# A change to a kernel

A Trainium2 kernel in raw Bass. Each change is traced through the code before it is run; then its result is given, and at the end why.

## The inputs

The reference program's inputs, by name, type and shape:

~~~text
x: float32 [32, 100, 128]
ctx_1024: float32 [32, 1444, 128]
mask_Bx1xSxS2_ik1: int32 [32, 1, 100, 1444]
mask_BxSxS2_ik1: int32 [32, 100, 1444]
mask_B_ik0: int32 [32]
g_xattn: float32 [4]
g_ffn: float32 [4]
L0_xattn_Wq: float32 [128, 128]
L0_xattn_bq: float32 [128]
L0_xattn_Wk: float32 [128, 128]
L0_xattn_bk: float32 [128]
L0_xattn_Wv: float32 [128, 128]
L0_xattn_bv: float32 [128]
L0_xattn_Wo: float32 [128, 128]
L0_xattn_bo: float32 [128]
L0_ffn_router_w: float32 [8, 128]
L0_ffn_rg: float32 [8, 128, 512]
L0_ffn_ru: float32 [8, 128, 512]
L0_ffn_rd: float32 [8, 512, 128]
L0_ffn_sg: float32 [128, 1024]
L0_ffn_su: float32 [128, 1024]
L0_ffn_sd: float32 [1024, 128]
L1_xattn_W_v: float32 [8, 8]
L1_xattn_W_o: float32 [128, 128]
L1_ffn_gw: float32 [128, 32]
L1_ffn_gb: float32 [32]
L1_ffn_w1: float32 [32, 128, 64]
L1_ffn_b1: float32 [32, 64]
L1_ffn_w3: float32 [32, 128, 64]
L1_ffn_b3: float32 [32, 64]
L1_ffn_w2: float32 [32, 64, 128]
L1_ffn_b2: float32 [32, 128]
L1_ffn_sw1: float32 [128, 128]
L1_ffn_sb1: float32 [128]
L1_ffn_sw3: float32 [128, 128]
L1_ffn_sb3: float32 [128]
L1_ffn_sw2: float32 [128, 128]
L1_ffn_sb2: float32 [128]
L2_xattn_Wq: float32 [128, 128]
L2_xattn_bq: float32 [128]
L2_xattn_Wk: float32 [128, 128]
L2_xattn_bk: float32 [128]
L2_xattn_Wv: float32 [128, 128]
L2_xattn_bv: float32 [128]
L2_xattn_ln_gamma: float32 [128]
L2_xattn_ln_beta: float32 [128]
L2_ffn_router_w: float32 [8, 128]
L2_ffn_gate_w: float32 [8, 352, 128]
L2_ffn_up_w: float32 [8, 352, 128]
L2_ffn_down_w: float32 [8, 128, 352]
L3_xattn_Wq: float32 [128, 128]
L3_xattn_Wk: float32 [128, 128]
L3_xattn_Wv: float32 [128, 128]
L3_xattn_Wo: float32 [128, 128]
L3_ffn_W_r: float32 [128, 128]
L3_ffn_W_k: float32 [128, 128]
L3_ffn_W_v: float32 [128, 128]
L3_ffn_mu_r: float32 [128]
L3_ffn_mu_k: float32 [128]
~~~

## The kernel

This version passes the check below. Parts that the changes do not touch are left out, as marked.

~~~python
import numpy as np
from contextlib import ExitStack
import concourse.bass as bass
from concourse import mybir
F32 = mybir.dt.float32
F32R = mybir.dt.float32r
BF16 = mybir.dt.bfloat16
I32 = mybir.dt.int32
ALU = mybir.AluOpType
ACT = mybir.ActivationFunctionType
AX = mybir.AxisListType
B = 32
S = 100
D = 128
KEYS = 1444
HEADS = 16
DK = D // HEADS
GROUPS = 4
HALF = HEADS // 2
KT = -(-KEYS // D)
# ... lines 21 to 23 left out
NCH = len(CHUNKS)
BLK = 4
TOK = BLK * S
NBLK = B // BLK
FAR = -1.0e30
def bc(ap, axis, n):
    ap = ap.unsqueeze(axis)
    shape = list(ap.shape)
    shape[axis] = n
    return ap.broadcast_to(shape)
# ... lines 34 to 37 left out
class Memory:
# ... lines 39 to 41 left out
    def sb(self, name, shape, dt=F32):
        return self.ctx.enter_context(self.nc.sbuf_tensor(f"{self.prefix}_{name}", shape, dt))
    def ps(self, name, shape, dt=F32):
        return self.ctx.enter_context(self.nc.psum_tensor(f"{self.prefix}_{name}", shape, dt))
# ... lines 46 to 81 left out
def layernorm_transposed(nc, name, x, xnT, ident):
    with ExitStack() as ctx:
        m = Memory(nc, ctx, name)
        st = m.sb("stats", [S, B, 6])
        mean = m.sb("mean", [S, B])
        rstd = m.sb("rstd", [S, B])
        tmp = m.sb("tmp", [S, 4, B])
        xn = m.sb("xn", [S, 2, BLK, D])
# ... lines 90 to 93 left out
        xn_ready = m.sem("xn_ready")
        turned = m.sem("turned")
        stored = m.sem("stored")
# ... lines 97 to 100 left out
            def step(ins):
                steps[0] += 1
                ins.then_inc(dve_step, 1)
                dve.wait_ge(dve_step, steps[0])
# ... lines 105 to 137 left out
RING = 3
LEAD = 16
def attention_phase(nc, name, x, xnT, ident, w, dram, scale, gate, mask=None, lens=None):
    with ExitStack() as ctx:
# ... lines 142 to 158 left out
        ones_row = sb("ones_row", [1, S])
        ctxT = sb("ctxT", [D, 2, KT * D])
        kf = sb("kf", [D, KEYS])
        khi = sb("khi", [D, KEYS], F32R)
        klo = sb("klo", [D, KEYS], F32R)
        stack = sb("stack", [D, 2, GROUPS, KEYS], F32R)
# ... lines 165 to 168 left out
        mx = sb("mx", [S, 2, HALF, NCH])
        nm = sb("nm", [S, 2, HALF])
        nmsp = sb("nmsp", [S, 2, 32], F32R)
# ... lines 172 to 176 left out
        mean, rstd, tmp = sb("mean", [S, B]), sb("rstd", [S, B]), sb("tmp", [S, 4, B])
        xn = sb("xn", [S, 2, BLK, D])
# ... lines 179 to 184 left out
        if mask is not None:
# ... lines 186 to 190 left out
            identb = sb("identb", [D, D], BF16)
# ... lines 192 to 196 left out
        if lens is not None:
# ... lines 198 to 200 left out
            vl = sb("vl", [D, B])
            alive = sb("alive", [D, B])
            keyno = sb("keyno", [D, KT])
            kbias = sb("kbias", [D, B, KT])
# ... lines 205 to 209 left out
        p_turn = [p_pv, p_mx[RING - 1]]
        passed = {e: sem("passed_" + e) for e in ("sp", "pool", "act", "dve", "pe")}
        kv_in, weights_in, pad_ready = sem("kv_in"), sem("weights_in"), sem("pad_ready")
        consts_ready = sem("consts_ready")
# ... lines 214 to 217 left out
        klo_ready = sem("klo_ready")
        ones_ready = sem("ones_ready")
        qs_ready = sem("qs_ready")
        ql_ready = sem("ql_ready")
        qblk_ready = sem("qblk_ready")
# ... lines 223 to 229 left out
        xn_ready, turned, stored = sem("xn_ready"), sem("turned"), sem("stored")
        if mask is not None:
            maskq_in, maskt_in = sem("maskq_in"), sem("maskt_in")
            maskq_ready, gone_ready, pen_ready = sem("maskq_ready"), sem("gone_ready"), sem("pen_ready")
            nneg_ready, em_ready = sem("nneg_ready"), sem("em_ready")
        if lens is not None:
            penq_ready = sem("penq_ready")
        block = ctx.enter_context(nc.Block())
        KV_LOADED, LOADED = 16 * len(kv_loads), 16 * len(loads)
# ... lines 239 to 244 stand in the diff
            turns[job] = len(turns)
# ... lines 246 to 256 stand in the diff
            if g == NEG_FIRST:
                take(mx_turn, ("neg", 0))
        for b in range(B):
            for u in range(UNITS):
                g = UNITS * b + u + LEAD
                if g < UNITS * B:
                    take(mx_turn, ("max", 2 * g))
                take(sc_turn, ("exp", UNITS * b + u))
                if b > 0:
                    for at, job in ((OUT_AT, "out"), (CONCAT_AT, "concat"), (WO_AT, "wo")):
                        if u == at:
                            take(mx_turn, (job, b - 1))
# ... lines 269 to 290 left out
        def full(eng, *job):
            if job in mx_turn:
                eng.wait_ge(mx_full, mx_turn[job] + 1)
            else:
                eng.wait_ge(sc_full, sc_turn[job] + 1)
        def taken(eng, *job):
            if job in mx_turn:
                eng.wait_ge(mx_free, mx_turn[job] + 1)
            else:
                eng.wait_ge(sc_free, sc_turn[job] + 1)
# ... lines 301 to 304 left out
        def _(sp):
# ... lines 306 to 318 left out
            def maskq_load(b):
                if mask is not None:
                    wait_some(sp, maskq_ready, b)
                    sp.dma_start(mq_i[:, :], mask[0][b]).then_inc(maskq_in, 16)
            def maskt_load(b):
                if mask is not None:
                    wait_some(sp, gone_ready, b)
                    sp.dma_start(mt_i[:, :], mask[1][b]).then_inc(maskt_in, 16)
# ... lines 327 to 351 left out
        def _(pool):
            pool.memset(ctxT[:, :, KEYS:KT * D], 0.0).then_inc(pad_ready, 1)
# ... lines 354 to 363 stand in the diff
                taken(pool, "k12", b)
                pool.tensor_tensor(klo[:, :], kf[:, :], khi[:, :].bitcast(F32), ALU.subtract).then_inc(klo_ready, 1)
            def q_low(b):
                pool.wait_ge(qs_ready, b + 1)
                pool.wait_ge(klo_ready, b + 1)
                pool.tensor_tensor(qs[64:96, :, :], qf[64:96, :, :], qs[64:96, :, :].bitcast(F32),
                                   ALU.subtract).then_inc(ql_ready, 1)
            def q_spread(b, h):
# ... lines 372 to 379 left out
                ins.then_inc(qblk_ready, 1)
            def neg_spread(b, h):
                pool.wait_ge(qblk_ready, min(2 * B, 2 * b + 3 + (h if b + 1 < B else 0)))
                if mask is not None:
                    pool.wait_ge(gone_ready, min(B, b + 1 + h))
                taken(pool, "neg", 2 * b + h)
# ... lines 386 to 388 left out
            def gone_keys(b):
                if mask is None:
# ... lines 391 to 394 left out
                    full(pool, "u", b - 2)
                apart(pool, passed["pool"])
# ... lines 397 to 407 stand in the diff
            neg_spread(0, 0)
            for b in range(B):
# ... lines 410 to 413 left out
                if b + 2 < B:
                    k_low(b + 2)
# ... lines 416 to 420 left out
        def _(act):
            def k_evac(job, b):
                o, n = (0, 1) if job == "k0" else (CHUNKS[1][0], 2)
                full(act, job, b)
                if job == "k0" and b > 0:
                    act.wait_ge(klo_ready, b)
                    for h in range(2):
                        act.wait_ge(stack_in[(b - 1) % 2][h], ((b - 1) // 2 + 1) * 96)
                size = CHUNKS[0][1] if n == 1 else CHUNKS[1][1]
                src = p_slot(job, b)[:, 0:n, 0:size]
                for i, dst in enumerate((kf, khi)):
                    dst_ = dst[:, o:o + n * size].rearrange("p (n c) -> p n c", n=n)
                    if bk is not None:
                        ins = act.activation(dst_, src, ACT.Identity, bias=bk[:, 0:1])
                    else:
                        ins = act.activation(dst_, src, ACT.Copy)
                ins.then_inc(sc_free, 1)
            def q_round(b):
                taken(act, "q", b)
                wait_some(act, qblk_ready, 2 * b)
                act.activation(qs[:, :, :], qf[:, :, :], ACT.Copy).then_inc(qs_ready, 1)
# ... lines 442 to 453 left out
            def pv_evac(b, h):
# ... lines 455 to 457 left out
                act.activation(osb[:, h, :], p_pv[:, 0:2 * S], ACT.Copy).then_inc(pv_out, 1)
            def exps(b, u):
# ... lines 460 to 466 left out
                if lens is not None:
                    apart(act, passed["act"])
                    act.activation(out_, in_, ACT.Exp, bias=kbias[0:rows, b:b + 1, kt], scale=scale).then_inc(sc_free, 1)
                else:
                    act.activation(out_, in_, ACT.Exp, scale=scale).then_inc(sc_free, 1)
            def pen_make(b):
                if mask is None:
                    return
                act.wait_ge(gone_ready, b + 1)
                if b >= 2:
                    full(act, "exp", UNITS * (b - 1) - 1)
                act.activation(pen[:, b % 2, :, :], gone[:, b % 2, :, :], ACT.Copy, scale=FAR).then_inc(pen_ready, 1)
            def em_make(b, h):
                if mask is None:
                    return
                act.wait_ge(nneg_ready, 2 * b + h + 1)
# ... lines 483 to 499 stand in the diff
            k_evac("k0", 1)
            k_evac("k12", 1)
            q_round(1)
# ... lines 503 to 528 left out
        def _(dve):
            steps = {"at": 0}
            def step(ins):
                steps["at"] += 1
                ins.then_inc(dve_step, 1)
                dve.wait_ge(dve_step, steps["at"])
            for b in range(B):
                steps["at"] += 1
# ... lines 537 to 563 stand in the diff
                src = p_ring("q", b)[0:96, 0:GROUPS * S].rearrange("p (g s) -> p g s", g=GROUPS)
                if bq is not None:
# ... lines 566 to 571 stand in the diff
                if mask is not None:
                    dve.wait_ge(maskq_in, b * 16 + 16)
                    nc.vector.tensor_scalar(mqf[:, b % 2, :], mq_i[:, :], 0.0, None,
                                            ALU.not_equal).then_inc(maskq_ready, 1)
                if lens is not None:
                    nc.vector.tensor_scalar(penq[:, b % 2, :], iota_q[:, :], vl[0:S, b:b + 1],
                                            -1.0e6 / scale, ALU.is_ge, ALU.mult).then_inc(penq_ready, 1)
# ... lines 579 to 602 left out
            def negate_max(b, h):
# ... lines 604 to 609 left out
                nc.vector.tensor_tensor(nmsp[:, h, HEADS + HALF * h:HEADS + HALF * h + HALF], nm[:, h, :],
                                        hi.bitcast(F32), ALU.subtract).then_inc(negm_ready, 1)
# ... lines 612 to 624 left out
            def u_copy(b):
                full(dve, "u", b)
                wait_some(dve, norm_ready, b - 1)
                nc.vector.tensor_copy(usb[:, b % 2, :, :].rearrange("p h d -> p (h d)"),
                                      p_ring("u", b)[0:S, 0:HEADS * 9]).then_inc(mx_free, 1)
            def normalise(b):
# ... lines 631 to 636 left out
                turned = p_ring("out", b)[0:S, :].rearrange("p (a t c) -> p a t c", a=2, c=32)
# ... lines 638 to 660 left out
                else:
                    nc.vector.tensor_copy(ctsb[:, :], src).then_inc(mx_free, 1)
            def update_x(b):
# ... lines 664 to 676 stand in the diff
                    neg_copy(0, 0)
            for b in range(B):
                for u in range(UNITS):
# ... lines 680 to 703 left out
        def _(pe):
            def ring(*job):
                wait_some(pe, mx_free, mx_turn[job] - RING + 1)
# ... lines 707 to 718 left out
            def v_proj(job, b):
                to = slot(job, b)
                for i in range(8 if job == "v01" else 4):
                    o = (i + (0 if job == "v01" else 8)) * D
                    ins = pe.matmul(to[:, i // 4, i % 4 * D:(i % 4 + 1) * D], ctxT[:, b % 2, o:o + D], wv[:, :],
                                    start=True, stop=True)
                ins.then_inc(sc_full, 1)
            def q_proj(b):
                to = ring("q", b)
                for g in range(GROUPS):
                    ins = pe.matmul(to[0:96, g * S:(g + 1) * S], wq[:, g, :], xnT[:, b * S:(b + 1) * S],
                                    start=True, stop=True)
                ins.then_inc(mx_full, 1)
            def u_proj(b):
                to = ring("u", b)
                taken(pe, "v2", b)
                pe.wait_ge(gone_ready, b + 1)
                for t in range(KT):
                    r = D if t < KT - 1 else LAST
                    ins = pe.matmul(to[0:S, 0:HEADS * 9].rearrange("p (h d) -> p h d", h=HEADS),
                                    gone[0:r, b % 2, t, :], v_aug[0:r, b % 2, t, :, 0:9],
                                    start=(t == 0), stop=(t == KT - 1))
                ins.then_inc(mx_full, 1)
# ... lines 742 to 802 left out
            def out_proj(b):
                to = ring("wo", b)
                taken(pe, "concat", b)
                ins = pe.matmul(to[0:S, 0:D], ctsb[:, :], wo[:, :], start=True, stop=bo is None)
                if bo is not None:
                    ins = pe.matmul(to[0:S, 0:D], ones_row[:, :], bo[:, :], start=False, stop=True)
                ins.then_inc(mx_full, 1)
# ... lines 810 to 834 stand in the diff
                    k_proj("k12", 1)
                if g == Q_FIRST:
                    q_proj(1)
# ... lines 838 to 883 left out
PACKED = 3
LEFT = 4 * S - PACKED * D
# ... lines 886 to 889 left out
def packed_attention_phase(nc, name, x, xnT, ident, w, dram, scale, gate, lens=None):
    with ExitStack() as ctx:
# ... lines 892 to 908 left out
        ones_row = sb("ones_row", [1, S])
        ctxT = sb("ctxT", [D, 2, KT * D])
        kf = sb("kf", [D, KEYS])
        khi = sb("khi", [D, KEYS], F32R)
        klo = sb("klo", [D, KEYS], F32R)
        stack = sb("stack", [D, 2, GROUPS, KEYS], F32R)
# ... lines 915 to 918 left out
        qleft = sb("qleft", [96, GROUPS * 5 * LEFT], F32R)
        mx = sb("mx", [D, 2, 2 * PACKED + 1, NCH])
        nm = sb("nm", [D, 2, 2 * PACKED + 1])
        nmsp = sb("nmsp", [D, 2, 32], F32R)
# ... lines 923 to 927 left out
        mean, rstd, tmp = sb("mean", [S, B]), sb("rstd", [S, B]), sb("tmp", [S, 4, B])
        xn = sb("xn", [S, 2, BLK, D])
# ... lines 930 to 934 left out
        if lens is not None:
# ... lines 936 to 938 left out
            vl = sb("vl", [D, B])
            alive = sb("alive", [D, B])
            keyno = sb("keyno", [D, KT])
            kbias = sb("kbias", [D, B, KT])
# ... lines 943 to 947 left out
        p_turn = [p_pv, p_mx[RING - 1]]
        passed = {e: sem("passed_" + e) for e in ("sp", "pool", "act", "dve", "pe")}
        kv_in, weights_in, pad_ready = sem("kv_in"), sem("weights_in"), sem("pad_ready")
        consts_ready = sem("consts_ready")
# ... lines 952 to 955 left out
        klo_ready = sem("klo_ready")
        ones_ready = sem("ones_ready")
        qs_ready = sem("qs_ready")
        ql_ready = sem("ql_ready")
        qblk_ready = sem("qblk_ready")
        qleft_ready, negm_ready = sem("qleft_ready"), sem("negm_ready")
# ... lines 962 to 967 left out
        xn_ready, turned, stored = sem("xn_ready"), sem("turned"), sem("stored")
        if lens is not None:
            penq_ready = sem("penq_ready")
        block = ctx.enter_context(nc.Block())
        KV_LOADED, LOADED = 16 * len(kv_loads), 16 * len(loads)
# ... lines 973 to 978 stand in the diff
            turns[job] = len(turns)
        for job in (("k0", 0), ("k12", 0), ("v01", 0), ("v2", 0)):
            take(sc_turn, job)
        take(mx_turn, ("q", 0))
# ... lines 983 to 1039 left out
        def taken(eng, *job):
            if job in mx_turn:
                eng.wait_ge(mx_free, mx_turn[job] + 1)
            else:
                eng.wait_ge(sc_free, sc_turn[job] + 1)
# ... lines 1045 to 1048 left out
        def _(sp):
            def stack_load(b, h):
                sp.wait_ge(klo_ready, b + 1)
# ... lines 1052 to 1079 left out
        @block.gpsimd
        def _(pool):
            pool.memset(ctxT[:, :, KEYS:KT * D], 0.0).then_inc(pad_ready, 1)
# ... lines 1083 to 1092 stand in the diff
                taken(pool, "k12", b)
                pool.tensor_tensor(klo[:, :], kf[:, :], khi[:, :].bitcast(F32), ALU.subtract).then_inc(klo_ready, 1)
            def q_low(b):
                pool.wait_ge(qs_ready, b + 1)
                pool.wait_ge(klo_ready, b + 1)
                pool.tensor_tensor(qs[64:96, :, :], qf[64:96, :, :], qs[64:96, :, :].bitcast(F32),
                                   ALU.subtract).then_inc(ql_ready, 1)
            def q_spread(b, h):
# ... lines 1101 to 1108 left out
                ins.then_inc(qblk_ready, 1)
            def q_left(b):
                if b > 0:
                    full(pool, "left", b - 1, NCH - 1)
                to = qleft[:, :].rearrange("p (g n) -> p g n", g=GROUPS)[:, :, 0:LEFT]
                pool.tensor_tensor(to, qs[:, :, S - LEFT:S].bitcast(F32), bc(bc(blk[0:96, 3], 1, GROUPS), 2, LEFT),
                                   ALU.mult).then_inc(qleft_ready, 1)
            def neg_spread(b, h):
                pool.wait_ge(qblk_ready, min(2 * B, 2 * b + 3 + (h if b + 1 < B else 0)))
                taken(pool, "neg", 2 * b + h)
# ... lines 1119 to 1121 left out
                                   bc(bc(nsb[96:128, :], 1, PACKED), 1, 2),
                                   bc(blk[96:128, at:at + 2 * PACKED].rearrange("p (g j) -> p g j", g=2), 3, D), ALU.mult)
                pool.tensor_tensor(to[:, :, PACKED * D:4 * S],
# ... lines 1125 to 1135 stand in the diff
            neg_spread(0, 0)
            for b in range(B):
                if b + 1 < B:
# ... lines 1139 to 1141 left out
                if b + 2 < B:
                    k_low(b + 2)
# ... lines 1144 to 1148 left out
        def _(act):
            def k_evac(job, b):
                o, n = (0, 1) if job == "k0" else (CHUNKS[1][0], 2)
                full(act, job, b)
                if job == "k0" and b > 0:
                    act.wait_ge(klo_ready, b)
                    for h in range(2):
                        act.wait_ge(stack_in[(b - 1) % 2][h], ((b - 1) // 2 + 1) * 96)
                size = CHUNKS[0][1] if n == 1 else CHUNKS[1][1]
                src = p_slot(job, b)[:, 0:n, 0:size]
                for i, dst in enumerate((kf, khi)):
                    dst_ = dst[:, o:o + n * size].rearrange("p (n c) -> p n c", n=n)
                    if bk is not None:
                        ins = act.activation(dst_, src, ACT.Identity, bias=bk[:, 0:1])
                    else:
                        ins = act.activation(dst_, src, ACT.Copy)
                ins.then_inc(sc_free, 1)
            def q_round(b):
                taken(act, "q", b)
                wait_some(act, qblk_ready, 2 * b)
                wait_some(act, qleft_ready, b)
                act.activation(qs[:, :, :], qf[:, :, :], ACT.Copy).then_inc(qs_ready, 1)
# ... lines 1171 to 1180 left out
            def pv_evac(b, h):
# ... lines 1182 to 1184 left out
                act.activation(osb[:, h, :], p_pv[:, 0:2 * S], ACT.Copy).then_inc(pv_out, 1)
            def exps(b, u):
# ... lines 1187 to 1192 left out
                in_ = p_slot("exp", at)[0:rows, :, 0:4 * S]
                if lens is not None:
                    apart(act, passed["act"])
# ... lines 1196 to 1212 stand in the diff
            k_evac("k12", 1)
            q_round(1)
            for b in range(B):
                for u in range(UNITS):
# ... lines 1217 to 1220 left out
                    if u == Q_AT + 2 and b + 2 < B:
                        q_round(b + 2)
# ... lines 1223 to 1229 left out
                    if u == K12_AT and b + 2 < B:
                        k_evac("k12", b + 2)
            pv_evac(B - 1, 1)
        @block.vector
        def _(dve):
            steps = {"at": 0}
            def step(ins):
                steps["at"] += 1
                ins.then_inc(dve_step, 1)
                dve.wait_ge(dve_step, steps["at"])
            for b in range(B):
                steps["at"] += 1
# ... lines 1242 to 1268 stand in the diff
                src = p_ring("q", b)[0:96, 0:GROUPS * S].rearrange("p (g s) -> p g s", g=GROUPS)
                if bq is not None:
# ... lines 1271 to 1276 stand in the diff
                if b >= 2:
                    taken(dve, "max", b - 2, 1, 2 * PACKED - 1, NCH - 1)
                nc.vector.tensor_scalar(penq[:, b % 2, :], iota_q[:, :], vl[:, b:b + 1],
                                        -1.0e6 / scale, ALU.is_ge, ALU.mult).then_inc(penq_ready, 1)
            reduced = []
            def reduce_max(job):
# ... lines 1283 to 1287 left out
                out_ = mx[0:rows, 0, 2 * PACKED, c:c + 1] if kind == "left" else mx[:, job[2], job[3], c:c + 1]
# ... lines 1289 to 1300 left out
            def negate_max(b, h):
# ... lines 1302 to 1309 left out
                nc.vector.tensor_tensor(nmsp[:, h, HEADS + HALF * h:HEADS + HALF * h + 2 * PACKED + 1], nm[:, h, :],
                                        hi.bitcast(F32), ALU.subtract).then_inc(negm_ready, 1)
# ... lines 1312 to 1325 left out
            def normalise(b):
# ... lines 1327 to 1329 left out
                turned = p_ring("out", b)[0:S, :].rearrange("p (a t c) -> p a t c", a=2, c=32)
# ... lines 1331 to 1348 left out
                    nc.vector.tensor_copy(ctsb[:, :], src).then_inc(mx_free, 1)
            def update_x(b):
# ... lines 1351 to 1357 stand in the diff
                    maximum(job_of(k))
                if g == LEFT_FIRST:
                    for c in range(NCH):
                        maximum(("left", 0, c))
                if g == Q_FIRST:
                    q_bias(1)
# ... lines 1364 to 1391 left out
        def _(pe):
            def ring(*job):
                wait_some(pe, mx_free, mx_turn[job] - RING + 1)
# ... lines 1395 to 1406 left out
            def v_proj(job, b):
                to = slot(job, b)
                for i in range(8 if job == "v01" else 4):
                    o = (i + (0 if job == "v01" else 8)) * D
                    ins = pe.matmul(to[:, i // 4, i % 4 * D:(i % 4 + 1) * D], ctxT[:, b % 2, o:o + D], wv[:, :],
                                    start=True, stop=True)
                ins.then_inc(sc_full, 1)
            def q_proj(b):
                to = ring("q", b)
                for g in range(GROUPS):
                    ins = pe.matmul(to[0:96, g * S:(g + 1) * S], wq[:, g, :], xnT[:, b * S:(b + 1) * S],
                                    start=True, stop=True)
                ins.then_inc(mx_full, 1)
# ... lines 1420 to 1488 left out
            def out_proj(b):
                to = ring("wo", b)
                taken(pe, "concat", b)
                ins = pe.matmul(to[0:S, 0:D], ctsb[:, :], wo[:, :], start=True, stop=bo is None)
                if bo is not None:
                    ins = pe.matmul(to[0:S, 0:D], ones_row[:, :], bo[:, :], start=False, stop=True)
                ins.then_inc(mx_full, 1)
# ... lines 1496 to 1521 stand in the diff
                    k_proj("k12", 1)
                if g == Q_FIRST:
                    q_proj(1)
# ... lines 1525 to 1570 left out
def dispatched_ffn_phase(nc, name, x, ident, w, gate, rows_by_slot, rows_by_token):
# ... lines 1572 to 1581 left out
    with ExitStack() as ctx:
# ... lines 1583 to 1589 left out
        before_ = sb("before", [S, S])
        lower = sb("lower", [S, 8, 8])
        st = sb("stats", [S, B, 6])
        mean = sb("mean", [S, B])
        rstd = sb("rstd", [S, B])
# ... lines 1595 to 1635 left out
        weights_in = sem("weights_in")
# ... lines 1637 to 1642 left out
        xn_ready, copied, turned = sem("xn_ready"), sem("copied"), sem("turned")
# ... lines 1644 to 1866 left out
            def step(ins):
                mark(ins)
                dve.wait_ge(dve_step, steps["at"])
# ... lines 1870 to 2001 left out
        def _(pe):
            def turn(mth):
                if needed(mth):
                    pe.wait_ge(xh_ready, mth)
                if mth > NBLK:
                    pe.wait_ge(xl_ready, mth)
                if mth < NBLK:
                    for j in range(BLK):
                        pe.wait_ge(xn_ready, BLK * mth + j + 1)
                        ins = pe.transpose(p_t[:, j * S:(j + 1) * S], sent[:, BLK * mth + j, 0, 0:D], ident[0:S, 0:S])
                else:
                    e = mth - NBLK
                    pe.wait_ge(got_in[e], 16)
                    for j in range(4):
                        ins = pe.transpose(p_t[:, j * SLOT:(j + 1) * SLOT], got[:, e, j, 0:D], ident[0:SLOT, 0:SLOT])
                ins.then_inc(turned, 1)
# ... lines 2018 to 2095 left out
def grouped_ffn_phase(nc, name, x, ident, w, gate, scratch):
# ... lines 2097 to 2105 left out
    with ExitStack() as ctx:
# ... lines 2107 to 2118 left out
        mean = sb("mean", [S, B])
        rstd = sb("rstd", [S, B])
        tmp = sb("tmp", [S, 4, B])
        xn = sb("xn", [S, 2, BLK, D])
# ... lines 2123 to 2149 left out
        weights_in, router_in = sem("weights_in"), sem("router_in")
# ... lines 2151 to 2154 left out
        xn_ready, turned = sem("xn_ready"), sem("turned")
# ... lines 2156 to 2311 left out
            def step(ins):
                mark(ins)
                settle()
# ... lines 2315 to 2428 left out
        def _(pe):
            done = {"y": 0, "w": 0}
            def turn(n):
                if needed(n):
                    pe.wait_ge(xh_ready, n)
                for j in range(BLK):
                    pe.wait_ge(xn_ready, BLK * n + j + 1)
                    ins = pe.transpose(p_t[:, j * S:(j + 1) * S], xn[:, n % 2, j, :], ident[0:S, 0:S])
                ins.then_inc(turned, 1)
# ... lines 2438 to 2515 left out
def sorted_ffn_phase(nc, name, x, ident, w, gate, rows_by_slot, rows_by_token):
    E = 8
    I = 352
# ... lines 2519 to 2526 left out
    with ExitStack() as ctx:
# ... lines 2528 to 2532 left out
        before_ = sb("before", [S, S])
# ... lines 2534 to 2536 left out
        mean, rstd, tmp = sb("mean", [S, B]), sb("rstd", [S, B]), sb("tmp", [S, 4, B])
# ... lines 2538 to 2578 left out
        weights_in = sem("weights_in")
# ... lines 2580 to 2584 left out
        xn_ready, turned, xT_ready, logits_ready = sem("xn_ready"), sem("turned"), sem("xT_ready"), sem("logits_ready")
# ... lines 2586 to 2727 left out
            def step(ins):
                mark(ins)
                dve.wait_ge(dve_step, steps["at"])
# ... lines 2731 to 2855 left out
            def turn(t):
                if t > 0:
                    pe.wait_ge(gl_ready, t)
                pe.wait_ge(got_in[t], 16)
                for j in range(4):
                    ins = pe.transpose(p_t[:, j * D:(j + 1) * D], got[:, t, j, 0:D], ident[:, :])
                ins.then_inc(g_turned, 1)
# ... lines 2863 to 2954 left out
        mx = sb("mx", [S, 2, NCH])
# ... lines 2956 to 2962 left out
        mean, rstd, tmp = sb("mean", [S, B]), sb("rstd", [S, B]), sb("tmp", [S, 4, B])
# ... lines 2964 to 2968 left out
        weights_in, later_in = sem("weights_in"), sem("later_in")
# ... lines 2970 to 2975 left out
        turned, turned_out, pv_done, oT_ready = sem("turned"), sem("turned_out"), sem("pv_done"), sem("oT_ready")
# ... lines 2977 to 3083 left out
            def step(ins):
                steps["at"] += 1
                ins.then_inc(dve_step, 1)
                dve.wait_ge(dve_step, steps["at"])
# ... lines 3088 to 3188 left out
            def q_proj(b):
                if b > 0:
                    pe.wait_ge(qk_ready, b)
                pe.matmul(p_q[:, 0:S], wq[:, :], xnT[:, b * S:(b + 1) * S], start=True, stop=True).then_inc(q_done, 1)
# ... lines 3193 to 3206 left out
            def turn(b, g):
                if b >= B:
                    return
                pe.wait_ge(exp_done, b + 1)
                if 3 * b + g >= 2:
                    pe.wait_ge(turned_out, 3 * b + g - 1)
                whole = probs[:, b % 2, 0:RUN * D].rearrange("p (k t) -> p t k", t=RUN)
                for t in range(GT[g]):
                    tile = 4 * g + t
                    src = whole[:, tile, :] if tile < RUN else probs[:, b % 2, RUN * D:KEYS]
                    r = D if tile < RUN else LAST
                    ins = pe.transpose(p_t[(3 * b + g) % 2][0:r, t * S:(t + 1) * S], src, ident[0:S, 0:S])
                ins.then_inc(turned, 1)
# ... lines 3220 to 3278 left out
        weights_in = sem("weights_in")
        rest_ready, old_ready, mix_ready = sem("rest_ready"), sem("old_ready"), sem("mix_ready")
        rk_done, gate_ready, pos_ready, act_ready = sem("rk_done"), sem("gate_ready"), sem("pos_ready"), sem("act_ready")
        v_done, y_ready, turned, x_done, zeroed = sem("v_done"), sem("y_ready"), sem("turned"), sem("x_done"), sem("zeroed")
# ... lines 3283 to 3377 left out
            def turn(n):
                pe.wait_ge(y_ready, num(n) + 1)
                if needed(num(n) - 1):
                    pe.wait_ge(x_done, num(n) - 1)
                for j in range(BLK):
                    ins = pe.transpose(p_y[par(n)][:, j * D:(j + 1) * D], y[:, par(n), j * S:(j + 1) * S], ident[:, :])
                ins.then_inc(turned, 1)
# ... lines 3385 to 3419 left out
        stored = ctx.enter_context(nc.semaphore("x_stored"))
# ... lines 3421 to 3425 left out
def flamingo_kernel(nc, A, out):
    with ExitStack() as ctx:
        x = ctx.enter_context(nc.sbuf_tensor("x_res", [S, B, D], F32))
        ident = ctx.enter_context(nc.sbuf_tensor("ident", [D, D], F32))
# ... lines 3430 to 3432 left out
        with nc.sbuf_tensor("xnT_a0", [D, B * S], F32) as xnT:
# ... lines 3434 to 3440 left out
        with nc.sbuf_tensor("xnT_a1", [D, B * S], F32) as xnT:
# ... lines 3442 to 3445 left out
        with nc.sbuf_tensor("xnT_a2", [D, B * S], F32) as xnT:
# ... lines 3447 to 3452 left out
        with nc.sbuf_tensor("xnT_a3", [D, B * S], F32) as xnT:
            w = {k: A["a3_" + k] for k in ("wq", "wk", "wv", "wo")} | {k: A[k] for k in ("blk", "keyno", "iota")}
            packed_attention_phase(nc, "a3", x, xnT, ident, w, dram, DK ** -0.5, gates[0:S, 3:4], lens=A["lens"])
        with nc.sbuf_tensor("xnT_f3", [D, B * S], F32) as xnT:
# ... lines 3457 to 3536 left out
~~~

## The check

Each version is built for the chip and then run in the instruction-level simulator with its race detector on. The run must end, and the outputs must be finite and agree with the reference within bounds. A version can fail by a data race, a semaphore race, a deadlock, NaN or inf, wrong values, a read of memory that it has not written, or a refusal by the build. The simulator fills memory that was never written with NaN and refuses most reads of bytes that still belong to an earlier tile.

## Change 1, to the kernel above

~~~diff
--- before.py
+++ after.py
@@ -239,6 +239,7 @@
         CONSTS = 6 + (1 if lens is not None else 0)
         OUT_AT, CONCAT_AT, WO_AT, NEG1_AT, U_AT, Q_AT, NEG0_AT = 2, 5, 8, 9, 13, 18, 21
         V01_AT, V2_AT, K0_AT, K12_AT = 9, 11, 13, 15
+        V01_FIRST, V2_FIRST, U_FIRST = 1, 2, 6
         K0_FIRST, K12_FIRST, Q_FIRST, NEG_FIRST = 5, 8, 11, 14
         sc_turn, mx_turn = {}, {}
         def take(turns, job):
@@ -246,11 +247,11 @@
         for job in (("k0", 0), ("k12", 0), ("v01", 0), ("v2", 0)):
             take(sc_turn, job)
         take(mx_turn, ("q", 0))
-        if mask is not None:
-            take(mx_turn, ("u", 0))
         for g in range(LEAD):
             take(mx_turn, ("max", 2 * g))
             take(mx_turn, ("max", 2 * g + 1))
+            if g == U_FIRST and mask is not None:
+                take(mx_turn, ("u", 0))
             for at, turns, job in ((K0_FIRST, sc_turn, "k0"), (K12_FIRST, sc_turn, "k12"), (Q_FIRST, mx_turn, "q")):
                 if g == at:
                     take(turns, (job, 1))
@@ -354,10 +355,9 @@
             pool.memset(v_aug[:, :, :, :, 8:16], 0.0).then_inc(ones_ready, 1)
             pool.wait_ge(ones_ready, 1)
             pool.memset(v_aug[:, :, :, :, 8:9], 1.0).then_inc(ones_ready, 1)
-            for i in range(2):
-                pool.wait_ge(ones_ready, 2 + i)
-                pool.memset(stack[96:128, i, :, :].bitcast(F32), 1.0).then_inc(ones_ready, 1)
-            pool.wait_ge(ones_ready, 4)
+            pool.wait_ge(ones_ready, 2)
+            pool.memset(stack[96:128, 0, :, :].bitcast(F32), 1.0).then_inc(ones_ready, 1)
+            pool.wait_ge(ones_ready, 3)
             pool.sem_inc(consts_ready, 4)
             def k_low(b):
                 wait_some(pool, qneg_ready, 2 * b - 2)
@@ -397,11 +397,15 @@
                 pool.tensor_scalar(gone[:, b % 2, :, :], mt_i[:, :].rearrange("p (t q) -> p t q", t=KT), 0.0, None,
                                    ALU.is_equal).then_inc(gone_ready, 1)
             pool.wait_ge(weights_in, LOADED)
-            k_low(0)
             q_low(0)
             q_spread(0, 0)
             gone_keys(0)
             q_spread(0, 1)
+            pool.wait_ge(qblk_ready, 2)
+            if mask is not None:
+                pool.wait_ge(gone_ready, 1)
+            pool.memset(stack[96:128, 1, :, :].bitcast(F32), 1.0).then_inc(ones_ready, 1)
+            pool.wait_ge(ones_ready, 4)
             k_low(1)
             q_low(1)
             q_spread(1, 0)
@@ -483,17 +487,21 @@
                 wait_some(act, norm_ready, b - 1)
                 act.activation(em[:, b % 2, HALF * h:HALF * h + HALF], nneg[:, h, :], ACT.Exp,
                                scale=scale).then_inc(em_ready, 1)
+            def x_out(n):
+                act.wait_ge(turned, n + 1)
+                act.activation(xnT[:, n * TOK:(n + 1) * TOK], p_turn[n % 2][:, 0:TOK], ACT.Copy).then_inc(stored, 1)
             act.wait_ge(kv_in, KV_LOADED)
             k_evac("k0", 0)
-            k_evac("k12", 0)
             act.wait_ge(var_ready, 1)
             act.activation(tmp[:, 3, :], tmp[:, 0, :], ACT.Sqrt).then_inc(root_ready, 1)
-            for n in range(NBLK):
-                act.wait_ge(turned, n + 1)
-                act.activation(xnT[:, n * TOK:(n + 1) * TOK], p_turn[n % 2][:, 0:TOK], ACT.Copy).then_inc(stored, 1)
+            k_evac("k12", 0)
+            x_out(0)
+            x_out(1)
+            q_round(0)
+            for n in range(2, NBLK):
+                x_out(n)
             act.wait_ge(weights_in, LOADED)
             act.wait_ge(consts_ready, CONSTS)
-            q_round(0)
             v_evac("v01", 0)
             v_evac("v2", 0)
             pen_make(0)
@@ -537,27 +545,11 @@
                 nc.vector.bn_stats(st[:, b, :], x[:, b, :]).then_inc(dve_step, 1)
             dve.wait_ge(dve_step, steps["at"])
             rstd_steps(nc, dve, step, st, mean[:, :], rstd[:, :], tmp, var_ready, root_ready, 1e-5)
-            for b in range(B):
-                n = b // BLK
-                if b % BLK == 0 and n >= 2:
-                    dve.wait_ge(turned, n - 1)
-                nc.vector.tensor_scalar(xn[:, n % 2, b % BLK, :], x[:, b, :], mean[:, b:b + 1], rstd[:, b:b + 1],
-                                        ALU.subtract, ALU.mult).then_inc(xn_ready, 1)
-            nc.vector.memset(nmsp[:, :, :].bitcast(F32), 0.0).then_inc(consts_ready, 1)
-            nc.vector.memset(ones_row[:, :], 1.0).then_inc(consts_ready, 1)
-            dve.wait_ge(weights_in, LOADED)
-            if mask is not None:
-                step(nc.vector.tensor_copy(identb[:, :], ident[:, :]))
             if lens is not None:
+                dve.wait_ge(weights_in, LOADED)
                 step(nc.vector.tensor_copy(vl[:, :], vl_i[:, :]))
                 step(nc.vector.tensor_scalar(alive[:, :], vl[:, :], 0.0, None, ALU.is_gt))
-                dve.wait_ge(stored, NBLK)
-                step(nc.vector.tensor_tensor(xnT[:, :].rearrange("p (b s) -> p b s", b=B),
-                                             xnT[:, :].rearrange("p (b s) -> p b s", b=B),
-                                             bc(alive[:, :], 2, S), ALU.mult))
-                step(nc.vector.tensor_tensor(kbias[:, :, :], bc(keyno[:, :], 1, B), bc(vl[:, :], 2, KT), ALU.is_ge))
-                nc.vector.tensor_scalar(kbias[:, :, :], kbias[:, :, :], -1.0e6, None, ALU.mult).then_inc(consts_ready, 1)
-            dve.wait_ge(consts_ready, CONSTS)
+                step(nc.vector.tensor_tensor(rstd[:, :], rstd[:, :], alive[0:S, :], ALU.mult))
             def q_bias(b):
                 full(dve, "q", b)
                 wait_some(dve, ql_ready, b)
@@ -566,6 +558,29 @@
                     nc.vector.tensor_tensor(qf[:, :, :], src, bc(bq[:, :], 2, S), ALU.add).then_inc(mx_free, 1)
                 else:
                     nc.vector.tensor_copy(qf[:, :, :], src).then_inc(mx_free, 1)
+            def normal(n):
+                if n >= 2:
+                    dve.wait_ge(turned, n - 1)
+                for b in range(n * BLK, (n + 1) * BLK):
+                    nc.vector.tensor_scalar(xn[:, n % 2, b % BLK, :], x[:, b, :], mean[:, b:b + 1], rstd[:, b:b + 1],
+                                            ALU.subtract, ALU.mult).then_inc(xn_ready, 1)
+            normal(0)
+            taken(dve, "k12", 0)
+            nc.vector.tensor_tensor(klo[:, :], kf[:, :], khi[:, :].bitcast(F32), ALU.subtract).then_inc(klo_ready, 1)
+            nc.vector.memset(nmsp[:, :, :].bitcast(F32), 0.0).then_inc(consts_ready, 1)
+            nc.vector.memset(ones_row[:, :], 1.0).then_inc(consts_ready, 1)
+            normal(1)
+            dve.wait_ge(weights_in, LOADED)
+            q_bias(0)
+            for n in range(2, NBLK):
+                normal(n)
+            dve.wait_ge(weights_in, LOADED)
+            if mask is not None:
+                step(nc.vector.tensor_copy(identb[:, :], ident[:, :]))
+            if lens is not None:
+                step(nc.vector.tensor_tensor(kbias[:, :, :], bc(keyno[:, :], 1, B), bc(vl[:, :], 2, KT), ALU.is_ge))
+                nc.vector.tensor_scalar(kbias[:, :, :], kbias[:, :, :], -1.0e6, None, ALU.mult).then_inc(consts_ready, 1)
+            dve.wait_ge(consts_ready, CONSTS)
             def mask_rows(b):
                 if b >= 2 and special:
                     taken(dve, "max", 2 * (UNITS * (b - 1) - 1) + 1)
@@ -664,13 +679,12 @@
                 full(dve, "wo", b)
                 nc.vector.scalar_tensor_tensor(x[:, b, :], p_ring("wo", b)[0:S, 0:D], gate, x[:, b, :], ALU.mult,
                                                ALU.add).then_inc(mx_free, 1)
-            q_bias(0)
             mask_rows(0)
-            if mask is not None:
-                u_copy(0)
             for g in range(LEAD):
                 maxima(g, 0)
                 maxima(g, 1)
+                if g == U_FIRST and mask is not None:
+                    u_copy(0)
                 if g == Q_FIRST:
                     q_bias(1)
                 if g == NEG_FIRST:
@@ -810,25 +824,31 @@
             pe.wait_ge(kv_in, KV_LOADED)
             k_proj("k0", 0)
             k_proj("k12", 0)
-            for n in range(NBLK):
+            def turn(n):
                 if n >= 2:
                     pe.wait_ge(stored, n - 1)
                 for j in range(BLK):
                     pe.wait_ge(xn_ready, n * BLK + j + 1)
                     ins = pe.transpose(p_turn[n % 2][:, j * S:(j + 1) * S], xn[:, n % 2, j, :], ident[0:S, 0:S])
                 ins.then_inc(turned, 1)
+            turn(0)
             pe.wait_ge(weights_in, LOADED)
+            pe.wait_ge(stored, 1)
+            q_proj(0)
+            for n in range(1, NBLK):
+                turn(n)
             pe.wait_ge(consts_ready, CONSTS)
+            pe.wait_ge(pad_ready, 1)
             pe.wait_ge(stored, NBLK)
-            q_proj(0)
-            pe.wait_ge(pad_ready, 1)
-            v_proj("v01", 0)
-            v_proj("v2", 0)
-            if mask is not None:
-                u_proj(0)
             for g in range(LEAD):
                 max_mm(2 * g)
                 max_mm(2 * g + 1)
+                if g == U_FIRST and mask is not None:
+                    u_proj(0)
+                if g == V01_FIRST:
+                    v_proj("v01", 0)
+                if g == V2_FIRST:
+                    v_proj("v2", 0)
                 if g == K0_FIRST:
                     k_proj("k0", 1)
                 if g == K12_FIRST:
@@ -973,6 +993,7 @@
         CONSTS = 8 + (1 if lens is not None else 0)
         OUT_AT, CONCAT_AT, WO_AT, NEG1_AT, Q_AT, NEG0_AT = 2, 5, 8, 9, 18, 21
         V01_AT, V2_AT, K0_AT, K12_AT = 9, 11, 13, 15
+        V01_FIRST, V2_FIRST = 1, 2
         K0_FIRST, K12_FIRST, Q_FIRST, LEFT_FIRST, NEG_FIRST = 5, 8, 10, 12, 15
         sc_turn, mx_turn = {}, {}
         def take(turns, job):
@@ -1083,10 +1104,9 @@
             pool.memset(v_aug[:, :, :, :, 8:16], 0.0).then_inc(ones_ready, 1)
             pool.wait_ge(ones_ready, 1)
             pool.memset(v_aug[:, :, :, :, 8:9], 1.0).then_inc(ones_ready, 1)
-            for i in range(2):
-                pool.wait_ge(ones_ready, 2 + i)
-                pool.memset(stack[96:128, i, :, :].bitcast(F32), 1.0).then_inc(ones_ready, 1)
-            pool.wait_ge(ones_ready, 4)
+            pool.wait_ge(ones_ready, 2)
+            pool.memset(stack[96:128, 0, :, :].bitcast(F32), 1.0).then_inc(ones_ready, 1)
+            pool.wait_ge(ones_ready, 3)
             pool.sem_inc(consts_ready, 4)
             def k_low(b):
                 wait_some(pool, qneg_ready, 2 * b - 2)
@@ -1125,11 +1145,14 @@
                                    nsb[96:128, 2 * LEFT * h:2 * LEFT * (h + 1)].rearrange("p (g n) -> p g n", g=2),
                                    bc(bc(blk[96:128, at + 2 * PACKED], 1, 2), 2, LEFT), ALU.mult).then_inc(qneg_ready, 1)
             pool.wait_ge(weights_in, LOADED)
-            k_low(0)
             q_low(0)
             q_spread(0, 0)
             q_spread(0, 1)
             q_left(0)
+            pool.wait_ge(qblk_ready, 2)
+            pool.wait_ge(qleft_ready, 1)
+            pool.memset(stack[96:128, 1, :, :].bitcast(F32), 1.0).then_inc(ones_ready, 1)
+            pool.wait_ge(ones_ready, 4)
             k_low(1)
             q_low(1)
             q_spread(1, 0)
@@ -1196,17 +1219,21 @@
                     act.activation(out_, in_, ACT.Exp, bias=kbias[0:rows, b:b + 1, kt], scale=scale).then_inc(sc_free, 1)
                 else:
                     act.activation(out_, in_, ACT.Exp, scale=scale).then_inc(sc_free, 1)
+            def x_out(n):
+                act.wait_ge(turned, n + 1)
+                act.activation(xnT[:, n * TOK:(n + 1) * TOK], p_turn[n % 2][:, 0:TOK], ACT.Copy).then_inc(stored, 1)
             act.wait_ge(kv_in, KV_LOADED)
             k_evac("k0", 0)
-            k_evac("k12", 0)
             act.wait_ge(var_ready, 1)
             act.activation(tmp[:, 3, :], tmp[:, 0, :], ACT.Sqrt).then_inc(root_ready, 1)
-            for n in range(NBLK):
-                act.wait_ge(turned, n + 1)
-                act.activation(xnT[:, n * TOK:(n + 1) * TOK], p_turn[n % 2][:, 0:TOK], ACT.Copy).then_inc(stored, 1)
+            k_evac("k12", 0)
+            x_out(0)
+            x_out(1)
+            q_round(0)
+            for n in range(2, NBLK):
+                x_out(n)
             act.wait_ge(weights_in, LOADED)
             act.wait_ge(consts_ready, CONSTS)
-            q_round(0)
             v_evac("v01", 0)
             v_evac("v2", 0)
             k_evac("k0", 1)
@@ -1242,27 +1269,11 @@
                 nc.vector.bn_stats(st[:, b, :], x[:, b, :]).then_inc(dve_step, 1)
             dve.wait_ge(dve_step, steps["at"])
             rstd_steps(nc, dve, step, st, mean[:, :], rstd[:, :], tmp, var_ready, root_ready, 1e-5)
-            for b in range(B):
-                n = b // BLK
-                if b % BLK == 0 and n >= 2:
-                    dve.wait_ge(turned, n - 1)
-                nc.vector.tensor_scalar(xn[:, n % 2, b % BLK, :], x[:, b, :], mean[:, b:b + 1], rstd[:, b:b + 1],
-                                        ALU.subtract, ALU.mult).then_inc(xn_ready, 1)
-            nc.vector.memset(nmsp[:, :, :].bitcast(F32), 0.0).then_inc(consts_ready, 1)
-            nc.vector.memset(qleft[:, :].bitcast(F32), 0.0).then_inc(consts_ready, 1)
-            nc.vector.memset(mx[:, :, :, :], 0.0).then_inc(consts_ready, 1)
-            nc.vector.memset(ones_row[:, :], 1.0).then_inc(consts_ready, 1)
-            dve.wait_ge(weights_in, LOADED)
             if lens is not None:
+                dve.wait_ge(weights_in, LOADED)
                 step(nc.vector.tensor_copy(vl[:, :], vl_i[:, :]))
                 step(nc.vector.tensor_scalar(alive[:, :], vl[:, :], 0.0, None, ALU.is_gt))
-                dve.wait_ge(stored, NBLK)
-                step(nc.vector.tensor_tensor(xnT[:, :].rearrange("p (b s) -> p b s", b=B),
-                                             xnT[:, :].rearrange("p (b s) -> p b s", b=B),
-                                             bc(alive[:, :], 2, S), ALU.mult))
-                step(nc.vector.tensor_tensor(kbias[:, :, :], bc(keyno[:, :], 1, B), bc(vl[:, :], 2, KT), ALU.is_ge))
-                nc.vector.tensor_scalar(kbias[:, :, :], kbias[:, :, :], -1.0e6, None, ALU.mult).then_inc(consts_ready, 1)
-            dve.wait_ge(consts_ready, CONSTS)
+                step(nc.vector.tensor_tensor(rstd[:, :], rstd[:, :], alive[0:S, :], ALU.mult))
             def q_bias(b):
                 full(dve, "q", b)
                 wait_some(dve, ql_ready, b)
@@ -1271,6 +1282,29 @@
                     nc.vector.tensor_tensor(qf[:, :, :], src, bc(bq[:, :], 2, S), ALU.add).then_inc(mx_free, 1)
                 else:
                     nc.vector.tensor_copy(qf[:, :, :], src).then_inc(mx_free, 1)
+            def normal(n):
+                if n >= 2:
+                    dve.wait_ge(turned, n - 1)
+                for b in range(n * BLK, (n + 1) * BLK):
+                    nc.vector.tensor_scalar(xn[:, n % 2, b % BLK, :], x[:, b, :], mean[:, b:b + 1], rstd[:, b:b + 1],
+                                            ALU.subtract, ALU.mult).then_inc(xn_ready, 1)
+            normal(0)
+            taken(dve, "k12", 0)
+            nc.vector.tensor_tensor(klo[:, :], kf[:, :], khi[:, :].bitcast(F32), ALU.subtract).then_inc(klo_ready, 1)
+            nc.vector.memset(nmsp[:, :, :].bitcast(F32), 0.0).then_inc(consts_ready, 1)
+            nc.vector.memset(qleft[:, :].bitcast(F32), 0.0).then_inc(consts_ready, 1)
+            nc.vector.memset(mx[:, :, :, :], 0.0).then_inc(consts_ready, 1)
+            nc.vector.memset(ones_row[:, :], 1.0).then_inc(consts_ready, 1)
+            normal(1)
+            dve.wait_ge(weights_in, LOADED)
+            q_bias(0)
+            for n in range(2, NBLK):
+                normal(n)
+            dve.wait_ge(weights_in, LOADED)
+            if lens is not None:
+                step(nc.vector.tensor_tensor(kbias[:, :, :], bc(keyno[:, :], 1, B), bc(vl[:, :], 2, KT), ALU.is_ge))
+                nc.vector.tensor_scalar(kbias[:, :, :], kbias[:, :, :], -1.0e6, None, ALU.mult).then_inc(consts_ready, 1)
+            dve.wait_ge(consts_ready, CONSTS)
             def mask_rows(b):
                 if lens is None:
                     return
@@ -1351,7 +1385,6 @@
                 full(dve, "wo", b)
                 nc.vector.scalar_tensor_tensor(x[:, b, :], p_ring("wo", b)[0:S, 0:D], gate, x[:, b, :], ALU.mult,
                                                ALU.add).then_inc(mx_free, 1)
-            q_bias(0)
             mask_rows(0)
             for g in range(LEAD):
                 for k in range(3 * g // 2, 3 * (g + 1) // 2):
@@ -1496,26 +1529,32 @@
             pe.wait_ge(kv_in, KV_LOADED)
             k_proj("k0", 0)
             k_proj("k12", 0)
-            for n in range(NBLK):
+            def turn(n):
                 if n >= 2:
                     pe.wait_ge(stored, n - 1)
                 for j in range(BLK):
                     pe.wait_ge(xn_ready, n * BLK + j + 1)
                     ins = pe.transpose(p_turn[n % 2][:, j * S:(j + 1) * S], xn[:, n % 2, j, :], ident[0:S, 0:S])
                 ins.then_inc(turned, 1)
+            turn(0)
             pe.wait_ge(weights_in, LOADED)
+            pe.wait_ge(stored, 1)
+            q_proj(0)
+            for n in range(1, NBLK):
+                turn(n)
             pe.wait_ge(consts_ready, CONSTS)
+            pe.wait_ge(pad_ready, 1)
             pe.wait_ge(stored, NBLK)
-            q_proj(0)
-            pe.wait_ge(pad_ready, 1)
-            v_proj("v01", 0)
-            v_proj("v2", 0)
             for g in range(LEAD):
                 for k in range(3 * g // 2, 3 * (g + 1) // 2):
                     max_mm(job_of(k))
                 if g == LEFT_FIRST:
                     for c in range(NCH):
                         left_mm(("left", 0, c))
+                if g == V01_FIRST:
+                    v_proj("v01", 0)
+                if g == V2_FIRST:
+                    v_proj("v2", 0)
                 if g == K0_FIRST:
                     k_proj("k0", 1)
                 if g == K12_FIRST:
~~~

### Trace

1. Hunks in order.
 - Attention constants: adds V01_FIRST, V2_FIRST, U_FIRST = 1, 2, 6.
 - Turn tables: ("u", 0) moves from mx turn 1 to after max 2g+1 at g = 6.
 - Pool start: `stack[96:128, 1]` leaves the constants; `ones_ready` stops at 3 before `sem_inc(consts_ready, 4)`.
 - Pool body: `k_low(0)` goes; the slot 1 memset comes after `q_spread(0, 1)`.
 - ACT: Sqrt goes between k0 and k12; `q_round(0)` goes between `x_out(1)` and `x_out(2)`, ahead of the consts wait.
 - DVE: `normal(n)` replaces the loop; DVE makes klo(0); `q_bias(0)` is early; `alive` scales `rstd` instead of `xnT`.
 - DVE tail: `u_copy(0)` goes to g = 6.
 - PE: `q_proj(0)` follows `turn(0)`; v01, v2 and u go inside the LEAD loop.
 - The packed phase gets the same hunks, without u and with the `qleft` and `mx` memsets.

2. Turn order. The sc table still reads k0, k12, v01, v2 = 0..3, then k0(1) at g = 5 and k12(1) at g = 8. PE issues v01 at g = 1 and v2 at g = 2, before 5; ACT evacuates v01, v2, k0(1), k12(1) in that order. The mx table reads q = 0, max 0 = 1, max 1 = 2, ..., max 13 = 14, u = 15, max 14 = 16. PE issues `u_proj(0)` after `max_mm(13)`, and DVE issues `u_copy(0)` after `maxima(6, 1)`. Both engines match the table. `u_proj(0)` needs `taken(pe, "v2", 0)`, `sc_free` >= 4, and the v2 product was issued at g = 2.

3. Does the start deadlock? PE: k0, k12, `turn(0)` (needs xn_ready 4), weights, stored 1, `q_proj(0)`, `turn(1)` (xn_ready 8). DVE: `normal(0)`, then `sc_free` >= 2, klo, memsets, `normal(1)`, `q_bias(0)`. ACT: k0, Sqrt after `var_ready`, k12, `x_out(0)`, `x_out(1)`, `q_round(0)`. k12 needs only PE's second job and the Sqrt, and DVE raises `var_ready` before waiting for k12. `x_out(0)` needs `turn(0)`, which needs `normal(0)`. `x_out(1)` needs `turn(1)`, which needs `q_proj(0)`, which needs stored 1. `q_round(0)` needs `mx_free` >= 1 from `q_bias(0)`, whose `mx_full` is already raised by PE. No cycle. Then `normal(2)` waits turned 1 and `turn(2)` waits stored 1; `turn(7)` waits stored 6 and `x_out(7)` gives stored 8 = NBLK.

4. PSUM at the start. `p_turn = [p_pv, p_mx[RING - 1]]`, so odd blocks use `p_mx[2]`. Turn 0 of a ring of three is taken to be `p_mx[0]`; the body of `p_ring` is left out. `q_proj(0)` fills 4 * 100 fp32 = 1600 bytes there, while `turn(1)` writes `p_mx[2]` and DVE reads `p_mx[0]`. Max 1 now has turn 2, hence `p_mx[2]`; its ring wait is for 2 - 3 + 1 = 0, no wait. Could it overwrite a transpose unread by ACT? `pe.wait_ge(stored, NBLK)` stands before the loop and closes it. Max 2 has turn 3 and waits `mx_free` >= 1, the end of `q_bias(0)`.

5. Early q. `q_proj(0)` reads `xnT[:, 0:S]`, written by `x_out(0)` and guarded by stored 1; `wq` is guarded by `weights_in`. `q_bias(0)` may read `bq`, and DVE waits for `weights_in` just before. `q_round(0)` lost the consts wait, and writes `qs`, which no constant memset printed here touches.

6. That lost wait also covered Pool's `q_left(0)`: it writes `qleft`, which DVE zeroes. Pool's chain is now `qs_ready` 1, after `q_round(0)`, after `mx_free` 1 from `q_bias(0)`. The `qleft` memset is ahead of `q_bias(0)` on DVE. The Trainium skill's tensor engine page calls the VectorE queue strict FIFO, and the vector engine page says the next op, if held, does not start until the pipe empties, but warns that this is not a visibility fence for a same-engine read of fresh data. Between memset and `q_bias(0)` stand the `mx` and `ones_row` memsets, four `tensor_scalar` and the wait for `mx_full`. The kernel's evacuations also mark only the last of two writes (`ins.then_inc(sc_free, 1)` covers `kf` and `khi`), so this form of order is the one it relies on. The suspicion closes, as the most delicate one.

7. klo by two engines. DVE waits `sc_free` >= 2, which covers k0 and k12, then raises `klo_ready` to 1. Pool's `k_low(1)` raises it to 2; is that ordered after? `q_low(0)` waits `klo_ready` >= 1 first, so the increments and the two writes are ordered. `k_low(1)` overwrites klo after `taken(pool, "k12", 1)`; ACT's `k_evac("k0", 1)` waited for both `stack_in` counts at 96, so the loads that read klo have ended. Operands are SBUF, all from partition 0, output F32R, a dtype DVE already writes in `nmsp`.

8. `stack[96:128, 1]`. Its memset no longer precedes the consts count. The batch 0 products use slot 0, whose memset precedes `sem_inc` through `ones_ready` 3. Can a batch 1 product read slot 1 too early? Pool waits `ones_ready` 4 before `q_low(1)` and `q_spread(1, 0)`, so the batch 1 query operand cannot exist sooner. The stack loads of batch 1 need `klo_ready` 2, raised after that same wait. The counts: consts is 4 + 2 = 6, plus 1 with lens; packed 4 + 4 = 8, plus 1. Both agree with CONSTS. The waits for `qblk_ready` 2, `gone_ready` 1 and `qleft_ready` 1 name increments already issued by Pool. The maximum-product body is left out, but a product of batch 1 needs its query block.

9. Lens. Before, columns of `xnT` for a dead batch were multiplied by 0. Now `rstd[:, b]` is multiplied by `alive[0:S, b]`, so (x - mean) * 0 = 0 before the transpose: the same zeros. `vl_i` arrives under `weights_in`, now awaited before the copy; each of the three operations uses `step`, so `normal(0)` sees the new `rstd`. Shapes [100, 32] match. The old `stored` wait guarded only the in-place `xnT` product, which is gone. `kbias` still counts in consts, and ACT waits for CONSTS before its first Exp.

10. Remaining items. `identb` was written after the two consts memsets before too; its first use follows later DVE work. `v_proj` needs `pad_ready` 1, kept before the loop. `gone_keys(0)` is still ahead of `pen_make(0)` and `u_proj(0)`, and needs nothing that PE withholds until g = 1. `mx` is zeroed before `dve.wait_ge(consts_ready, CONSTS)`, ahead of the first maximum. `ones_row` is read only in `out_proj`, after PE's consts wait.

11. Weighing. No step leads to a failure. The riskiest new access is Pool's write of `qleft` without the consts wait, closed by `taken(act, "q", 0)` behind DVE's in-order work; next is the slot 1 memset, closed by `pool.wait_ge(ones_ready, 4)`. The left-out bodies of `max_mm`, `slot` and the SP loads keep some doubt. The forecast is that the version passes.

Verdict before the run: it passes the check (chance of passing: 86 in 100).

### Result

The version passed the check. It also gave the right result on a Trainium2 chip.

## Why change 1 passed

A near version failed with a data race:

~~~text
RaceCondition: Single-core race (core 0)
WRITE(a0_qleft) without proper synchronization with prior op WRITE(a0_qleft) which is Pool instruction #15, but this WRITE is only synchronized with Pool instructions through #4.
Prior Instruction I-786 :  PL TensorTensor out=[dt.float32r@a0_qleft_set:[[320, 96], [80, 4], [1, 16]]] in=[dt.float32@a0_qs_set+84:[[400, 96], [100, 4], [1, 16]], dt.float32@a0_blk_set+3:[[20, 96], [0, 4], [0, 16]]] op=AluOpType.mult  update:S[a0_qleft_ready]++1
Current Instruction I-4788 : DVE Memset out=[dt.float32@a0_qleft_set:[[320, 96], [1, 320]]] mode=Const constant=0  update:S[a0_consts_ready]++1
~~~

From that version to this one:

~~~diff
--- before.py
+++ after.py
@@ -568,4 +568,6 @@
             taken(dve, "k12", 0)
             nc.vector.tensor_tensor(klo[:, :], kf[:, :], khi[:, :].bitcast(F32), ALU.subtract).then_inc(klo_ready, 1)
+            nc.vector.memset(nmsp[:, :, :].bitcast(F32), 0.0).then_inc(consts_ready, 1)
+            nc.vector.memset(ones_row[:, :], 1.0).then_inc(consts_ready, 1)
             normal(1)
             dve.wait_ge(weights_in, LOADED)
@@ -573,6 +575,4 @@
             for n in range(2, NBLK):
                 normal(n)
-            nc.vector.memset(nmsp[:, :, :].bitcast(F32), 0.0).then_inc(consts_ready, 1)
-            nc.vector.memset(ones_row[:, :], 1.0).then_inc(consts_ready, 1)
             dve.wait_ge(weights_in, LOADED)
             if mask is not None:
@@ -1292,4 +1292,8 @@
             taken(dve, "k12", 0)
             nc.vector.tensor_tensor(klo[:, :], kf[:, :], khi[:, :].bitcast(F32), ALU.subtract).then_inc(klo_ready, 1)
+            nc.vector.memset(nmsp[:, :, :].bitcast(F32), 0.0).then_inc(consts_ready, 1)
+            nc.vector.memset(qleft[:, :].bitcast(F32), 0.0).then_inc(consts_ready, 1)
+            nc.vector.memset(mx[:, :, :, :], 0.0).then_inc(consts_ready, 1)
+            nc.vector.memset(ones_row[:, :], 1.0).then_inc(consts_ready, 1)
             normal(1)
             dve.wait_ge(weights_in, LOADED)
@@ -1297,8 +1301,4 @@
             for n in range(2, NBLK):
                 normal(n)
-            nc.vector.memset(nmsp[:, :, :].bitcast(F32), 0.0).then_inc(consts_ready, 1)
-            nc.vector.memset(qleft[:, :].bitcast(F32), 0.0).then_inc(consts_ready, 1)
-            nc.vector.memset(mx[:, :, :, :], 0.0).then_inc(consts_ready, 1)
-            nc.vector.memset(ones_row[:, :], 1.0).then_inc(consts_ready, 1)
             dve.wait_ge(weights_in, LOADED)
             if lens is not None:
~~~

The weak point is `qleft` in the packed phase. DVE zeroes it, and Pool's `q_left(0)` writes query values into it. The change moves `q_round(0)` ahead of ACT's `act.wait_ge(consts_ready, CONSTS)`, which used to hold Pool back until the memset had counted.

What holds now is the place of `nc.vector.memset(qleft[:, :].bitcast(F32), 0.0)` before `q_bias(0)` on DVE. The memset is followed by `q_bias(0)`, which raises `mx_free`; then come `taken(act, "q", b)` in `q_round(0)`, `qs_ready`, Pool's `q_low(0)`, the spreads and `q_left(0)`. The Trainium skill's tensor engine page calls the VectorE queue strict FIFO, so the increment on the later `q_bias(0)` also covers the memset ahead of it.

The near version had the memset after `for n in range(2, NBLK)`, behind `q_bias(0)`. The chain then released Pool while the memset was still to come, and DVE had no wait on `q_left(0)` before it. The message names exactly that pair: the Pool TensorTensor I-786 (Pool #15), whose input offset 84 is `S - LEFT`, and the DVE Memset I-4788, synchronized with Pool only through #4. A late memset could zero the leftover queries. The rule is from the message: two writes of the same bytes on two engines need an ordering chain.

The trace in hindsight. The forecast was right. Step 6 decided it: it found the lost consts wait, named `qleft`, and closed it by the memset standing ahead of `q_bias(0)`; the near version's race is that same pair. Step 4 took turn 0 to be `p_mx[0]` with the body of `p_ring` left out, and step 8 rested partly on the unprinted product bodies and, for the unpacked phase, on its unprinted stack loads. The pass settles both doubts for the simulator, together with the two-engine `klo` of step 7; the chip run gave a right result.

To carry over. When a consumer is moved ahead of a constants barrier, list every buffer whose initial memset that barrier covered, and check that each memset comes before the producer's increment that now releases the other engine's writes.
